# A change to a kernel

A Trainium2 kernel in raw Bass. Each change is traced through the code before it is run; then its result is given, and at the end why.

## The inputs

From the reference program:

~~~python
kernel_name = 'mk_gnn_resnorm_d4_gnn_r8_b8fc40'
~~~

The reference program's inputs, by name, type and shape:

~~~text
x: float32 [12500, 64]
src: int32 [200000]
dst: int32 [200000]
edge_attr_32: float32 [200000, 32]
edge_attr_64: float32 [200000, 64]
edge_attr_64_n2: float32 [200000, 64]
edge_attr_64_n3: float32 [200000, 64]
L0_gnn_Wq: float32 [64, 64]
L0_gnn_bq: float32 [64]
L0_gnn_Wk: float32 [64, 64]
L0_gnn_bk: float32 [64]
L0_gnn_Wv: float32 [64, 64]
L0_gnn_bv: float32 [64]
L0_gnn_Ws: float32 [64, 64]
L0_gnn_bs: float32 [64]
L0_gnn_Wg: float32 [192, 1]
L0_gnn_bg: float32 [1]
L0_gnn_ln_g: float32 [64]
L0_gnn_ln_b: float32 [64]
L0_gnn_prelu_a: float32 []
L1_gnn_W: float32 [64, 128]
L1_gnn_attn_l: float32 [2, 64]
L1_gnn_attn_r: float32 [2, 64]
L1_gnn_bn_gamma: float32 [64]
L1_gnn_bn_beta: float32 [64]
L2_gnn_W_msg: float32 [128, 64]
L2_gnn_W_q: float32 [128, 64]
L2_gnn_W_k: float32 [128, 64]
L2_gnn_W_out: float32 [64, 64]
L2_gnn_gamma: float32 [64]
L2_gnn_beta: float32 [64]
L3_gnn_msg_w1: float32 [2, 96, 64]
L3_gnn_msg_b1: float32 [2, 64]
L3_gnn_msg_w2: float32 [2, 64, 64]
L3_gnn_msg_b2: float32 [2, 64]
L3_gnn_upd_w1: float32 [128, 64]
L3_gnn_upd_b1: float32 [64]
L3_gnn_upd_w2: float32 [64, 64]
L3_gnn_upd_b2: float32 [64]
~~~

## The kernel

This version passes the check below. Parts that the changes do not touch are left out, as marked.

~~~python
from contextlib import ExitStack
import numpy as np
import concourse.bass as bass
from concourse import mybir
F32 = mybir.dt.float32
I32 = mybir.dt.int32
U32 = mybir.dt.uint32
U8 = mybir.dt.uint8
ALU = mybir.AluOpType
ACT = mybir.ActivationFunctionType
AX = mybir.AxisListType
P = 128
J = 28
G = 7
QUAD = 4
ENDS, LATE = (4, 3), 3
FD = 64
# ... lines 18 to 27 left out
def at(i, per, k):
    return i * per + k
def hold(e, sem, value, passed):
    e.wait_ge(sem, value)
    e.sem_inc(passed, 1)
def rows_of(i, b, size):
    return bass.ds(i * (2 * size) + b * size, size)
def bcast(ap, axis, n):
    a = ap.unsqueeze(axis)
    shape = list(a.shape)
    shape[axis] = n
    return a.to_broadcast(shape)
class Program:
    def __init__(self, nc, ins, out, n_nodes, real_pp, ctx):
        self.nc, self.ins, self.out, self.ctx = nc, ins, out, ctx
        self.n_nodes = n_nodes
        self.edges_pp = ins["src"].shape[1]
        self.real_pp, self.spare = real_pp, self.edges_pp - real_pp
        self.nodes_pp = ins["x"].shape[0] // P
        self.n_edges = P * self.edges_pp
        self.n_rows = P * self.nodes_pp
        self.chunks = self.edges_pp // J
# ... lines 50 to 54 left out
        self.gather_width = (2 * FD, FD, FD, P)
        def dram(name, shape, dt=F32):
            return nc.dram_tensor(name, shape, dt).ap()
        n, e = self.n_rows, self.n_edges
        self.qv_table = dram("qv_table", [n, 2 * FD])
        self.k_table = dram("k_table", [n, FD])
        self.k_edges = dram("k_edges", [e, FD])
        self.row_at = dram("row_at", [self.chunks // 2, 2 * 2 * P], U32)
        self.er_table = dram("er_table", [n, 2])
        self.er_edges = dram("er_edges", [e, 2])
        self.end_table = dram("end_table", [n, 1])
        self.x_tables = [dram(f"x_table{k}", [n, FD]) for k in (1, 2)]
        self.hidden_table = dram("hidden_table", [n, P])
        self.shape = [(4, 16), (2, 64), (1, 64), (0, 128)]
        self.width = [h * (d + 2) if h else d for h, d in self.shape]
        self.sums = [dram(f"sums{k}", [e, w]) for k, w in enumerate(self.width)]
        def keep(name, shape, dt=F32):
            return ctx.enter_context(nc.sbuf_tensor(name, shape, dt))
        self.x = keep("x_now", [P, self.nodes_pp, FD])
        self.aux = keep("aux_now", [P, self.nodes_pp, FD])
        self.same = keep("same", [P, self.edges_pp])
        self.pen = keep("pen", [P, self.edges_pp])
# ... lines 77 to 83 stand in the diff
        self.x_share = keep("x_share", [P, self.nodes_pp])
        self.mean_share = keep("mean_share", [P, self.nodes_pp])
        self.bias_share = keep("bias_share", [P, self.nodes_pp])
        self.skip_gate = keep("skip_gate", [P, self.nodes_pp])
        self.msg_bias = keep("msg_bias", [P, FD])
        self.eps = keep("eps", [P, 2])
        self.ident = keep("ident", [P, P])
        self.ones = keep("ones", [P, P])
        self.chain = keep("chain", [P, P])
        self.chain_t = keep("chain_t", [P, P])
        self.chain_pen = keep("chain_pen", [P, P])
        self.first = keep("first_dst", [P, 1])
        self.first_index = keep("first_index", [P, 1], U32)
        self.fix_from = keep("fix_from", [P, 1], U32)
        self.fix_to = keep("fix_to", [P, 1], U32)
        self.param = {}
        for name in BC:
            self.param[name] = keep("bc_" + name, [P, int(np.prod(ins[name].shape))])
        self.gate_bias = keep("gate_bias", [P, 1])
        self.slope = keep("prelu_slope", [P, 1])
        self.w_nodes = keep("w_nodes", [P, 2, 4 * FD])
        self.gate_a = keep("gate_a", [P, FD])
# ... lines 106 to 131 left out
def in_turn(groups, *stages, per=1):
    for step in range(per * (groups - 1) + max(lag for lag, _ in stages) + 1):
        for lag, stage in reversed(stages):
            g, off = divmod(step - lag, per)
            if off == 0 and 0 <= g < groups:
                stage(g)
def setup_phase(p, sems):
    nc, ins = p.nc, p.ins
    Q, T = p.find_rows // P, p.nodes_pp
    with ExitStack() as ctx:
        sb = lambda n, s, d=F32: ctx.enter_context(nc.sbuf_tensor(n, s, d))
        sem = lambda n: sems.enter_context(nc.semaphore(n))
# ... lines 144 to 187 left out
        def _(e):
# ... lines 189 to 197 left out
            e.iota(p.lim_i[:, :], pattern=[[0, 1]], base=p.edges_pp, channel_multiplier=p.edges_pp)
            e.iota(p.node_i[:, :], pattern=[[1, T]], base=0, channel_multiplier=T).then_inc(before_in, 1)
        @block.vector
        def _(e):
# ... lines 202 to 217 left out
            e.tensor_reduce(holder[:, :], reached[:, :, :], AX.X, ALU.add)
# ... lines 219 to 247 left out
def search_phase(p, sems):
    nc, ins = p.nc, p.ins
# ... lines 250 to 254 left out
    with ExitStack() as ctx:
        sb = lambda n, s, d=F32: ctx.enter_context(nc.sbuf_tensor(n, s, d))
        sem = lambda n: sems.enter_context(nc.semaphore(n))
        dst_f = sb("dst_f", [P, p.edges_pp + 1])
# ... lines 259 to 282 left out
        xt_ps = ctx.enter_context(nc.psum_tensor("xt_ps", [P, 2, QUAD, P], F32))
        proj_ps = ctx.enter_context(nc.psum_tensor("proj_ps", [P, QUAD, 2, 4 * FD], F32))
        to_pe, from_pe = sem("setup_to_pe"), sem("setup_from_pe")
        s_got = [sem(f"s_got{g}") for g in range(groups)]
        s_end, s_endst, s_last, s_shifted = sem("s_end"), sem("s_endst"), sem("s_last"), sem("s_shifted")
        s_index, s_fix = sem("s_index"), sem("s_fix")
        s_xps, s_xt = sem("s_xps"), sem("s_xt")
        s_proj, s_taken = sem("s_proj"), sem("s_taken")
        s_outst = [sem(f"s_outst{u}") for u in range(outs)]
        stored = lambda u: 32 * len(batches[u::outs])
        aside = sb("aside_numbers", [p.chunks // 2, 2 * P], U32)
        aside_f = sb("aside_f", [p.chunks // 2, 2, 2 * P])
        aside_at = sb("aside_at", [p.chunks // 2, 2, 2 * P], U32)
        s_aside, s_at, s_atst = sem("s_aside"), sem("s_at"), sem("s_atst")
        er_cleared, s_counted = sem("er_cleared"), sem("s_counted")
        s_quartered = sem("s_quartered")
        block = ctx.enter_context(nc.Block(no_gpsimd_drain=True))
        @block.sync
        def _(e):
            def late(to, of):
                e.dma_start(to, of).then_inc(p.late, 16)
                p.lates += 16
# ... lines 305 to 311 stand in the diff
            load(e, p.w1[:, :], ins["L1_gnn_W"])
            for h in range(2):
                load(e, p.w1_heads[h * FD:(h + 1) * FD, :], ins["L1_gnn_W"][:, h * FD:(h + 1) * FD])
            with nc.allow_non_contiguous_dma(reason="four short columns"):
                for k, name in enumerate("lr"):
                    load(e, p.att_cols[:, 2 * k:2 * k + 2], ins[f"L1_gnn_attn_{name}"].rearrange("h d -> d h"))
            for c in range(24, p.chunks):
                clear_chunk(p, e, c)
            column = lambda name: ins[name].unsqueeze(1)
            for k in range(2):
                for n in range(2):
                    late(p.w3_x[n * FD:(n + 1) * FD, n * P + k * FD:n * P + (k + 1) * FD],
                         ins["L3_gnn_msg_w1"][k, 0:FD, :])
                late(p.w3_msg[k * FD:(k + 1) * FD, :], ins["L3_gnn_msg_w2"][k, :, :])
            late(p.w3_um[:, :], ins["L3_gnn_upd_w1"][FD:P, :])
            late(p.w2_mk[:, 0:FD], ins["L2_gnn_W_msg"])
            late(p.w2_mk[:, FD:P], ins["L2_gnn_W_k"])
            with nc.allow_non_contiguous_dma(reason="short columns"):
                for n in range(2):
                    s = slice(n * FD, (n + 1) * FD)
                    late(p.w2_qr[s, s], ins["L2_gnn_W_q"][0:FD, :])
                    late(p.w2_qe[s, s], ins["L2_gnn_W_q"][FD:P, :])
# ... lines 334 to 337 left out
                    late(p.bn_affine[s, 0:1], column("L1_gnn_bn_gamma"))
                    late(p.bn_affine[s, 1:2], column("L1_gnn_bn_beta"))
            for k in range(2):
                e.dma_start(p.er_edges.rearrange("(p j) f -> p (j f)", p=P)[:, k * p.edges_pp:(k + 1) * p.edges_pp],
                            p.zeros[:, 0:p.edges_pp]).then_inc(er_cleared, 16)
            e.wait_ge(s_end, 1)
            e.dma_start(p.end_table.rearrange("(p t) a -> p (t a)", p=P), ends[:, :]).then_inc(s_endst, 16)
            e.wait_ge(s_at, 1)
            e.dma_start(p.row_at, aside_at.rearrange("r n f -> r (n f)")).then_inc(s_atst, 16)
            e.wait_ge(er_cleared, 32)
            e.wait_ge(p.late, p.lates)
            e.wait_ge(s_atst, 16)
        @block.gpsimd
        def _(e):
            for t in range(T):
                if t % G == 0:
                    after(e, s_counted, t // G - ring + 1)
                e.indirect_dma_start(picked[:, t % (ring * G), :], None, ins["dst_table"],
                                     bass.IndirectOffsetOnAxis(ap=p.row_u[:, t:t + 1], axis=0))\
                    .then_inc(s_got[t // G], 16)
            for u in range(outs):
                e.wait_ge(s_outst[u], stored(u))
# ... lines 360 to 366 stand in the diff
            for t in [*range(1, T), 0]:
                if t == 1:
                    e.wait_ge(s_index, 1)
                    e.wait_ge(p.k_cleared, 16 * p.chunks)
                if t == half:
                    e.wait_ge(s_endst, 16)
                    e.indirect_dma_start(fix_f[:, :], None, p.end_table,
                                         bass.IndirectOffsetOnAxis(ap=p.first_index[:, 0:1], axis=0))\
                        .then_inc(s_fix, 16)
                    e.wait_ge(s_index, 2)
                if t == 0:
                    e.wait_ge(s_index, 3)
                e.indirect_dma_start(p.k_edges, bass.IndirectOffsetOnAxis(ap=p.start_ix[:, t:t + 1], axis=0),
                                     k_all[:, t, :], None, bounds_check=p.n_edges - 1,
                                     oob_is_err=False).then_inc(p.k_sent, 16)
        @block.vector
        def _(e):
            e.memset(dst_f[:, 0:1], -1.0)
            e.wait_ge(p.dst_in, 16)
            e.tensor_copy(dst_f[:, 1:], p.dst_i[:, :])
            e.tensor_copy(p.node[:, :], p.node_i[:, :])
            e.tensor_copy(node_ps[:, :], p.node_i[:, :])
# ... lines 389 to 395 left out
            def ends_of(g):
# ... lines 397 to 401 left out
                e.tensor_reduce(count[:, now], compared[:, :, :], AX.X, ALU.add)
# ... lines 403 to 489 left out
            e.tensor_tensor(p.same[:, :], dst_f[:, 1:], dst_f[:, 0:p.edges_pp], ALU.is_equal)
# ... lines 491 to 515 left out
            for g in range(0, T, 2 * G):
# ... lines 517 to 519 left out
                e.tensor_reduce(p.skip_gate[:, g:g + 2 * G], gated, AX.X, ALU.add)
                e.drain()
            e.tensor_copy(fix_lim[:, :], p.lim_i[:, :])
            e.tensor_reduce(chained[:, :], p.chain[:, :], AX.X, ALU.max)
# ... lines 524 to 588 left out
                o, rows = b % outs, slice(8 * b, 8 * b + 2 * len(batches[b]))
                e.wait_ge(s_taken, min(2 * b + 2, len(units)))
                e.dma_start(p.qv_table.rearrange("(p t) f -> p t f", p=P)[:, rows, :],
                            qv_out[o][:, 0:2 * len(batches[b]), :]).then_inc(s_outst[o], 16)
                e.dma_start(p.k_table.rearrange("(p t) f -> p t f", p=P)[:, rows, :], k_all[:, rows, :])\
                    .then_inc(s_outst[o], 16)
            in_turn(len(batches), (0, move), (2, store))
            for u in range(outs):
                e.wait_ge(s_outst[u], stored(u))
class EdgePhase:
    def __init__(self, p, layer, ctx, gather_from, gather_into, parts=1, gathered=None, merged=False):
        nc = p.nc
        self.p, self.k = p, layer
        self.heads, self.depth = p.shape[layer]
        self.width = p.width[layer]
        self.rounds = p.chunks // 2
        self.gather_from, self.gather_into = gather_from, gather_into
        tag = f"edge{layer}"
        self.sb = lambda n, s, d=F32: ctx.enter_context(nc.sbuf_tensor(f"{tag}_{n}", s, d))
        self.ps = lambda n, s: ctx.enter_context(nc.psum_tensor(f"{tag}_{n}", s, F32))
        self.sem = lambda n: ctx.enter_context(nc.semaphore(f"{tag}_{n}"))
        h = self.heads
# ... lines 611 to 618 stand in the diff
        self.gathered = gathered if self.begun else \
            [[self.sem(f"gathered{b}_{c}") for c in range(parts)] for b in (0, 1)]
        self.alone = 2 if self.begun else 0
        self.rows_free = [self.sem(f"rows_free{b}") for b in (0, 1)]
        self.attr_free = [self.sem(f"attr_free{b}") for b in (0, 1)]
        self.ready = [self.sem(f"ready{b}") for b in (0, 1)]
        self.stored = [self.sem(f"stored{b}") for b in (0, 1)]
        self.val_free = [self.sem(f"val_free{b}") for b in (0, 1)]
        self.summed = self.sem("summed")
        self.part_summed, self.tail_ready = self.sem("part_summed"), self.sem("tail_ready")
        self.cut, self.end = 0, J
        self.passed = self.sem("passed")
        self.opening = self.alone + 1
        self.sync_helps = layer in SYNC_HELPS
        self.scalar_step = 1 if layer in SCALAR_HELPS else 2 if layer in SCALAR_HELPS_SECOND else 0
        self.taken_off = 16 * (self.sync_helps + (self.scalar_step > 0))
        wide = p.gather_width[layer]
        self.flat_from = gather_from.rearrange("n f -> (n f)").rearrange("(o n) -> o n", o=1).bitcast(U8)
        self.row_bytes = BYTES * wide
        self.first_at = 2 * P * (1 if wide == P else 0)
        assert p.gather_width[layer] in (FD, P) and gather_from.shape[1] == wide
        if self.sync_helps:
            self.sync_rows = self.sb("sync_rows", [P, wide])
            self.sync_in, self.placed, self.last_in = self.sem("sync_in"), self.sem("placed"), self.sem("last_in")
            self.at_sync, self.at_sync_in = self.sb("at_sync", [1, P], U32), self.sem("at_sync_in")
        if self.scalar_step:
            self.scalar_rows_now = self.sb("scalar_rows", [P, wide])
            self.scalar_in, self.laid, self.other_in = self.sem("scalar_in"), self.sem("laid"), self.sem("other_in")
            self.at_scalar, self.at_scalar_in = self.sb("at_scalar", [1, P], U32), self.sem("at_scalar_in")
# ... lines 648 to 650 left out
        if h:
            by_head = lambda a: a.rearrange("p (h j) -> p h j", h=h)
            self.peak = [self.sb(f"peak{b}", [P, h, J + 1]) for b in (0, 1)]
            self.weight_arg = self.sb("weight_arg", [P, h, J])
            self.decay_arg = self.sb("decay_arg", [P, h, J])
            self.merged = merged
            if self.merged:
                self.pens = by_head(self.sb("pens", [P, h * (J + 1)])[:, :])
                self.scores = by_head(self.in_bank(h * (J + 1)))
                self.pen_now, self.score = self.pens[:, :, 1:], self.scores[:, :, 1:]
                self.pen_of = lambda now: bcast(p.pen[:, now], 1, h)
                self.lag = by_head(self.in_bank(h * J))
            else:
                self.pen_now = self.in_bank(J)
                self.pen_of = lambda now: p.pen[:, now]
                self.score = by_head(self.in_bank(h * J))
                self.lag = by_head(self.in_bank(h * J))
            self.weight = by_head(self.in_bank(h * J))
            self.to_exp, self.weighed, self.decayed = self.sem("to_exp"), self.sem("weighed"), self.sem("decayed")
    def in_bank(self, n):
        at_ = self.taken_of_bank
        self.taken_of_bank += n
        assert self.taken_of_bank <= 512
        return self.bank[:, at_:at_ + n]
# ... lines 675 to 682 stand in the diff
        def store(b, now):
            e.dma_start(out[:, now, :], self.sums[b][:, :, :]).then_inc(self.stored[b], 16)
        for b in (0, 1):
            e.sem_inc(self.stored[b], 1)
            load(b, b)
        def turn(i, helped=False, helps_next=False, others=None):
# ... lines 689 to 701 stand in the diff
                    if b == 0:
                        if helped:
                            hold(e, self.placed, at(i, 16, 16), self.passed)
                        hold(e, self.at_sync_in, at(i - (self.opening - 1), 16, 16), self.passed)
                    self.fetch(e, slice(b * P // 2, (b + 1) * P // 2), self.at_sync, self.sync_rows, self.sync_in)
                hold(e, self.ready[b], at(i, 1, 1), self.passed)
                store(b, rows_of(i, b, J))
        if self.sync_helps:
            self.load_numbers(e, self.opening, 0, self.at_sync, self.at_sync_in)
            for i in range(self.opening):
                turn(i, False, i == self.opening - 1, 16 * (i + 1) if self.scalar_step else None)
            if self.scalar_step == 2:
                pairs = (self.rounds - 1 - self.opening) // 2
                assert self.opening + 2 * pairs == self.rounds - 1
                with e.Fori(0, pairs - 1) as k:
                    turn(k * 2 + self.opening, True, True, at(k, 16, 16 * (self.opening + 1)))
                    turn(k * 2 + (self.opening + 1), True, True)
                turn(self.rounds - 3, True, True, 16 * (self.opening + pairs))
                turn(self.rounds - 2, True, False)
            else:
                with e.Fori(self.opening, self.rounds - 2) as i:
# ... lines 723 to 739 left out
    def by_sync(self, i):
        return self.sync_helps and i in range(self.opening, self.rounds - 1)
# ... lines 742 to 744 left out
    def fetch(self, e, rows, numbers, to, landed):
        for first in range(rows.start, rows.stop, BATCH):
            now = slice(first, min(first + BATCH, rows.stop))
            _, starts = self.p.nc.values_load_multi_w_load_instructions(
                numbers[:, now],
                engines=[e.engine], min_val=0, max_val=self.row_bytes * (self.p.n_rows - 1),
                skip_runtime_bounds_check_because="src holds node numbers below n_nodes")
            for r, start in zip(range(now.start, now.stop), starts):
                e.dma_start(to[r:r + 1, :].bitcast(U8), self.flat_from[:, bass.ds(start, self.row_bytes)])\
                    .then_inc(landed, 16)
    def load_numbers(self, e, i, which, to, landed):
        now = slice(self.first_at + which * P, self.first_at + (which + 1) * P)
        e.dma_start(to[:, :], self.p.row_at[bass.ds(i, 1), now]).then_inc(landed, 16)
    def place(self, e, i, more):
        fetched = i - self.opening
        hold(e, self.sync_in, at(fetched, 16 * P, 16 * P), self.passed)
        if more:
            self.load_numbers(e, i + 1, 0, self.at_sync, self.at_sync_in)
        hold(e, self.rows_free[1], at(i, 1, 1), self.passed)
        e.dma_start(self.gather_into(self.buffer(i, 1)[0], J - 1), self.sync_rows[:, :]).then_inc(self.placed, 16)
    def tell_last(self, e, n):
        e.wait_ge(self.last_in, 16 * n)
        e.sem_inc(self.placed, 16)
    def tell_other(self, e, others):
        hold(e, self.other_in, others, self.scalar_passed)
        e.sem_inc(self.laid, 16)
    def lay_rows(self, e, i, n, more):
        hold(e, self.scalar_in, at(n, 16 * P, 0), self.scalar_passed)
        if more:
            self.load_numbers(e, i + self.scalar_step, 1, self.at_scalar, self.at_scalar_in)
        hold(e, self.rows_free[1], at(i, 1, 1), self.scalar_passed)
        e.dma_start(self.gather_into(self.buffer(i, 1)[0], J - 2), self.scalar_rows_now[:, :]).then_inc(self.laid, 16)
    def fetch_rows(self, e, rows, ready=None):
        if ready is not None:
            i, n, laid = ready
            if laid:
                hold(e, self.laid, at(i, 16, 16), self.scalar_passed)
            hold(e, self.at_scalar_in, at(n, 16, 16), self.scalar_passed)
# ... lines 783 to 801 left out
        quarter = P // 4
        def two(i, k, tells, lays):
            both(i, lay=(i, k, True) if lays else None, tell=None if lays else 16 * (first + 1),
                 rows=(slice(0, quarter), slice(quarter, half)), ready=(i, k, lays))
            both(i + 1, tell=tells, rows=(slice(half, half + quarter), slice(half + quarter, whole)))
        pairs = (self.rounds - 2 - first) // 2
        assert first + 2 * pairs == self.rounds - 2
        two(first, 0, 16 * (first + 2), False)
        with e.Fori(1, pairs) as k:
            two(k * 2 + first, k, at(k, 16, 16 * (first + 2)), True)
        both(self.rounds - 2, lay=(self.rounds - 2, pairs, False))
    def store_cut(self, e):
        first, out = (2 * self.rounds - 1) * J, self.p.sums[self.k].rearrange("(p j) f -> p j f", p=P)
        e.wait_ge(self.cut_laid, 1)
        e.dma_start(out[:, first:first + self.cut, :], self.sums[1][:, 0:self.cut, :]).then_inc(self.stored[1], 16)
    def all_stored(self, b):
        return 16 * (self.rounds + (1 if b and self.cut else 0)) + 1
    def gpsimd(self, e):
        for b in (0, 1):
            e.sem_inc(self.rows_free[b], 1)
        done = self.p.begun if self.begun else 0
        for i in range(self.rounds):
# ... lines 824 to 832 stand in the diff
                        e.wait_ge(self.rows_free[b], i + 1)
                last = self.p.last if n == self.p.chunks - 1 else J
                for j in range(last):
                    aside = b == 1 and n < self.p.chunks - 1
                    last_alone = aside and self.sync_helps and j == J - 1
# ... lines 838 to 843 stand in the diff
                                         bass.IndirectOffsetOnAxis(ap=now[:, j:j + 1], axis=0))\
                        .then_inc(landed, 16)
    def buffer(self, i, b):
        if not self.begun:
            return b, (i, 1, 1)
# ... lines 849 to 855 stand in the diff
            spare = min(max((c + 1) * J // self.parts - self.p.last, 0), J // self.parts)
            if spare < J // self.parts:
                e.wait_ge(self.gathered[u][c], (times * per + more) * columns - 16 * spare)
            return
        off = self.taken_off
        if c < self.parts - 1 or not off:
            e.wait_ge(self.gathered[u][c], at(times, per * columns, more * columns))
            return
        if not self.begun:
            e.wait_ge(self.gathered[u][c], at(i, columns - off * b, columns - off * b))
# ... lines 866 to 880 stand in the diff
            self.wait_part(e, i, b, c)
    def wait_attrs(self, e, i, b, n):
        e.wait_ge(self.attr_in[b], at(i, 16 * n, 16 * n))
    def values(self, b):
        h, d = self.heads, self.depth
        return self.val[b][:, :, 1:].rearrange("p (h d) j -> p h d j", h=h)[:, :, 0:d, :]
    def weights(self, b):
        h, d = self.heads, self.depth
        return self.val[b][:, :, 1:].rearrange("p (h d) j -> p h d j", h=h)[:, :, d, :]
    def clear_carries(self, e):
        for b in (0, 1):
            e.sem_inc(self.val_free[b], 1)
        e.memset(self.val[1][:, :, J], 0.0)
        if self.heads:
            e.memset(self.peak[1][:, :, J], FAR)
            if self.merged:
                e.memset(self.pens[:, :, 0], FAR)
        e.drain()
    def carry_values(self, e, i, b):
        e.wait_ge(self.val_free[b], at(i, 1, 1))
        e.tensor_copy(self.val[b][:, :, 0], self.val[1 - b][:, :, J])
        if self.heads and self.merged:
# ... lines 903 to 908 left out
    def running_softmax(self, e, i, b, first=0, end=J):
        h, peak, score, now = self.heads, self.peak[b], self.score, slice(first, end)
# ... lines 911 to 917 left out
        for n in range(0 if self.merged and whole else h):
            e.tensor_tensor_scan(out=peak[:, n, 1 + first:1 + end], data0=pen, data1=score[:, n, now],
                                 initial=peak[:, n, first:first + 1], op0=ALU.add, op1=ALU.max)
        e.drain()
        e.tensor_tensor(self.weight_arg[:, :, now], score[:, :, now], peak[:, :, 1 + first:1 + end], ALU.subtract)
# ... lines 923 to 927 left out
    def exponentials(self, e, i, b, decay, more=None):
        now = slice(0, J) if more is None else self.columns(more)
        weights = self.weights(b) if more is None else self.by_head(self.part(more))[:, :, self.depth, :]
# ... lines 931 to 937 left out
    def wait_weights(self, e, i, b, more=0):
        e.wait_ge(self.weighed, at(i, 2, 1 + b + more))
    def wait_decay(self, e, i, b, more=0):
        e.wait_ge(self.decayed, at(i, 2, 1 + b + more))
    def columns(self, more):
# ... lines 943 to 961 left out
        now = self.part(more)[:, first:first + n, :].rearrange("p f j -> p (f j)")
# ... lines 963 to 965 left out
        now = self.val[b][:, first:first + n, :].rearrange("p f j -> p (f j)")
# ... lines 967 to 1002 left out
class Chained:
    def __init__(self, ph, peaks_ps, turned_ps, sums_ps):
        self.ph, self.h, self.d, self.n = ph, ph.heads, ph.depth, ph.summed_rows
# ... lines 1006 to 1021 left out
    def gpsimd(self, e, drained=False):
        ph = self.ph
# ... lines 1024 to 1028 left out
        e.indirect_dma_start(self.row[:, :], None, table,
                             bass.IndirectOffsetOnAxis(ap=ph.p.fix_from[:, 0:1], axis=0)).then_inc(self.got, 16)
        e.wait_ge(self.fixed, 1)
        e.indirect_dma_start(table, bass.IndirectOffsetOnAxis(ap=ph.p.fix_to[:, 0:1], axis=0),
# ... lines 1033 to 1035 left out
    def vector(self, e):
        ph, p, h, n = self.ph, self.ph.p, self.h, self.n
# ... lines 1038 to 1049 left out
        e.tensor_reduce(self.reach[:, :], self.wide[:, :, :], AX.X, ALU.max)
# ... lines 1051 to 1093 left out
def edge_phase_0(p):
    nc = p.nc
    rows = 17
    with ExitStack() as ctx:
        tiles = p.qv_tiles
        ph = EdgePhase(p, 0, ctx, p.qv_table, lambda b, j: tiles[b][:, j, :], J // QUAD, p.qv_gathered,
                       merged=True)
# ... lines 1101 to 1107 left out
        product = ph.sb("product", [P, FD, J])
        k_turned, k_used = ph.sem("k_turned"), ph.sem("k_used")
        first_in, x_again = ph.sem("first_in"), ph.sem("x_again")
        ph.split = 2 * rows
        ph.end = -(-p.last // QUAD) * QUAD
        ph.cut, ph.cut_laid, cut_summed = ph.end - 2 * QUAD, ph.sem("cut_laid"), ph.sem("cut_summed")
# ... lines 1114 to 1131 left out
        def _(e):
# ... lines 1133 to 1137 left out
            def chunks(i, both=(0, 1)):
                for b in both:
# ... lines 1140 to 1142 left out
                    for half in (0, 1):
# ... lines 1144 to 1156 left out
                        e.tensor_tensor(product[:, 32 * half:32 * half + 32, :], k_ps[:, :, 1:],
                                        q[:, 32 * half:32 * half + 32, :], ALU.mult)
                        e.drain()
                    e.tensor_reduce(ph.score, product.rearrange("p (h d) j -> p h j d", h=4), AX.X, ALU.add)
# ... lines 1161 to 1178 left out
            def part_of_last(more):
                i, now = ph.rounds - 1, ph.columns(more)
# ... lines 1181 to 1183 left out
                e.tensor_tensor(product[:, :, now], k_rows[:, :, 1 + now.start:1 + now.stop],
                                rows_now[:, now, 0:FD].rearrange("p j f -> p f j"), ALU.mult)
                e.drain()
                e.tensor_reduce(ph.score[:, :, now], product[:, :, now].rearrange("p (h d) j -> p h j d", h=4),
                                AX.X, ALU.add)
# ... lines 1189 to 1216 left out
        def _(e):
            def turn_k(i, b, k):
                e.wait_ge(k_used, at(i, 2, k + 1))
                ph.wait_attrs(e, i if k < 2 else i + 1, b, 1)
                same = p.same[:, bass.ds(i * (2 * J) + k * J, J)]
# ... lines 1222 to 1226 left out
            def both(i, lay=None, tell=None, rows=None, ready=None):
                if lay:
                    ph.lay_rows(e, *lay)
                for b in (0, 1):
# ... lines 1231 to 1235 left out
                    if b == 0 and tell is not None:
# ... lines 1237 to 1250 left out
def edge_phase_1(p):
    nc = p.nc
    rows = 17
    with ExitStack() as ctx:
        g = [ctx.enter_context(nc.sbuf_tensor(f"g{b}", [P, J, FD], F32)) for b in (0, 1)]
        ph = EdgePhase(p, 1, ctx, p.x_tables[0], lambda b, j: g[b][:, j, :], J // QUAD)
        bond = [ph.sb(f"bond{b}", [P, J, FD]) for b in (0, 1)]
        product = ph.sb("product", [P, J, 2, FD])
# ... lines 1259 to 1267 left out
        er = ph.sb("er", [P, p.edges_pp, 2])
        er_in, same_laid = ph.sem("er_in"), ph.sem("same_laid")
        same = bond_banks.rearrange("p n f -> p (n f)")[:, 0:p.edges_pp]
        ph.split = FD + 1 + 17
        ph.end = -(-p.last // QUAD) * QUAD
        ph.cut, ph.cut_laid, cut_summed = ph.end - 3 * QUAD, ph.sem("cut_laid"), ph.sem("cut_summed")
# ... lines 1274 to 1287 left out
        def _(e):
# ... lines 1289 to 1297 left out
            def logits(i, b, begin, end):
# ... lines 1299 to 1307 left out
                e.tensor_tensor(product[:, now, :, :], bcast(g[b][:, now, :], 2, 2),
                                bcast(attn_l, 1, end - begin), ALU.mult)
                e.drain()
                e.tensor_reduce(dots[:, :, now], product[:, now, :, :].rearrange("p j h d -> p h j d"), AX.X, ALU.add)
                e.drain()
            def chunks(i, both=(0, 1), pieces=((0, J),)):
                for b in both:
# ... lines 1315 to 1321 left out
                    e.tensor_tensor(ph.score, damped, joint[:, :, :], ALU.max)
# ... lines 1323 to 1337 left out
            def part_of_last(more):
                i, now = ph.rounds - 1, ph.columns(more)
# ... lines 1340 to 1344 left out
                e.tensor_tensor(product[:, now, :, :], bcast(rows_now, 2, 2), bcast(attn_l, 1, n_now), ALU.mult)
                e.drain()
                e.tensor_reduce(dots[:, :, now], product[:, now, :, :].rearrange("p j h d -> p h j d"), AX.X, ALU.add)
                e.drain()
                columns = slice((2 * i + 1) * J + now.start, (2 * i + 1) * J + now.stop)
                e.tensor_tensor(joint[:, :, now], dots[:, :, now], er[:, columns, :].rearrange("p j h -> p h j"), ALU.add)
# ... lines 1351 to 1353 left out
                e.tensor_tensor(ph.score[:, :, now], damped[:, :, now], joint[:, :, now], ALU.max)
# ... lines 1355 to 1384 left out
        def _(e):
# ... lines 1386 to 1392 left out
            def both(i, lay=None, tell=None, rows=None, ready=None):
                if lay:
                    ph.lay_rows(e, *lay)
                for b in (0, 1):
# ... lines 1397 to 1401 left out
                    if b == 0 and tell is not None:
                        ph.tell_other(e, tell)
            ph.scalar_rounds(e, both)
            i = ph.rounds - 1
            ph.exponentials(e, i, 0, decay)
            lay_bond(i, 1, 1)
            ph.lay_out(e, i, 0)
            ph.exponentials(e, i, 1, cut_decay(0), 0)
            e.wait_ge(cut_summed, 1)
            ph.lay_out_cut(e, lambda to, of: e.activation(to, of, ACT.Copy))
            ph.exponentials(e, i, 1, cut_decay(1), 1)
            ph.lay_out_first(e)
            chained.scalar(e)
def edge_phase_2(p):
    nc = p.nc
    quads = J // QUAD
    per = 2 * quads
    rows = 13
    with ExitStack() as ctx:
        se = [ctx.enter_context(nc.sbuf_tensor(f"se{b}", [P, J, P], F32)) for b in (0, 1)]
        ph = EdgePhase(p, 2, ctx, p.x_tables[1], lambda b, j: se[b][:, j, 0:FD], quads)
        eh = [ph.sb(f"eh{b}", [P, J, FD]) for b in (0, 1)]
        qr = [ph.sb(f"qr{b}", [P, J, FD]) for b in (0, 1)]
        qe = [ph.sb(f"qe{b}", [P, J, FD]) for b in (0, 1)]
        se_t = [ph.sb(f"se_t{u}", [P, QUAD, P]) for u in (0, 1)]
# ... lines 1427 to 1433 stand in the diff
        ps = lambda n: ctx.enter_context(nc.psum_tensor(n, [P, QUAD, P], F32))
        se_ps = [ps(f"se_ps{u}") for u in (0, 1)]
        q_ps = [ps(f"q_ps{u}") for u in (0, 1)]
        mk_ps = [ps(f"mk_ps{u}") for u in (0, 1)]
        joined = ph.sem("joined")
        turned = ph.sem("turned")
        moved = ph.sem("moved")
        multiplied = ph.sem("multiplied")
        taken = ph.sem("taken")
        scored = ph.sem("scored")
        msg_free = ph.sem("msg_free")
        ph.split = 3 * rows
        ph.end = -(-p.last // QUAD) * QUAD
        ph.cut, ph.cut_laid, cut_summed = ph.end - 2 * QUAD, ph.sem("cut_laid"), ph.sem("cut_summed")
        def cut_decay(more):
            wide = 1 + (ph.end - ph.cut if more else ph.cut)
            flat = decay.rearrange("p h f j -> p h (f j)")[:, :, 0:rows * wide]
            return flat.rearrange("p h (f j) -> p h f j", j=wide)
        bank = lambda tile: tile.rearrange("p n f -> p (n f)")
        chained = Chained(ph, bank(se_ps[0]), bank(se_ps[1]), bank(q_ps[0]))
        block = ctx.enter_context(nc.Block(no_gpsimd_drain=True))
        @block.sync
# ... lines 1456 to 1463 left out
        def _(e):
# ... lines 1465 to 1481 left out
            def multiply(i, b, c):
# ... lines 1483 to 1487 left out
                for j in range(QUAD):
                    e.matmul(mk_ps[u][:, j, :], se_t[u][:, j, :], p.w2_mk[:, :], start=True, stop=True)
# ... lines 1490 to 1511 left out
        def _(e):
# ... lines 1513 to 1521 left out
            def take(i, b, c):
# ... lines 1523 to 1526 left out
                e.activation(q_now[u][:, :, :], qo_ps[:, :, :].rearrange("p a (c f) -> p (a c) f", c=2),
                             ACT.Copy)
                e.activation(msg[:, QUAD * c:QUAD * (c + 1), :], mk_ps[u][:, :, 0:FD], ACT.Copy)\
# ... lines 1530 to 1562 left out
        def _(e):
            ph.clear_carries(e)
            kept = decay[:, 0, :, :].rearrange("p f j -> p (f j)")
            x_share, beta = kept[:, 0:p.nodes_pp], kept[:, p.nodes_pp:p.nodes_pp + FD]
            e.tensor_copy(x_share, p.x_share[:, :])
            e.tensor_copy(beta, p.param["L2_gnn_beta"][:, :])
            e.drain()
            e.tensor_tensor(p.aux[:, :, :], p.x[:, :, :], bcast(x_share, 2, FD), ALU.mult)
            e.drain()
            shifts = [tile.rearrange("p n (u f) -> p (n u) f", u=2) for tile in mk_ps]
            for k, first in enumerate(range(0, p.nodes_pp, 2 * QUAD)):
                now = slice(first, min(first + 2 * QUAD, p.nodes_pp))
                n, shift = now.stop - now.start, shifts[k % 2]
                e.tensor_tensor(shift[:, 0:n, :], bcast(beta, 1, n), bcast(p.live[:, now], 2, FD), ALU.mult)
                e.drain()
                e.tensor_tensor(p.aux[:, now, :], p.aux[:, now, :], shift[:, 0:n, :], ALU.add)
            e.drain()
            e.memset(decay[:, :, :, 0], 0.0)
            e.drain()
            e.sem_inc(scored, 2)
            e.sem_inc(msg_free, 1)
            def weigh(i, b, c):
                n = b * quads + c
# ... lines 1586 to 1596 stand in the diff
                e.drain()
                e.tensor_scalar(ph.score, score[:, :, :], 0.125, None, ALU.mult)
                ph.carry_values(e, i, b)
                ph.running_softmax(e, i, b)
                ph.wait_decay(e, i, b)
                e.tensor_tensor(ph.values(b)[:, 0, :, :], msg[:, :, :].rearrange("p j d -> p d j"),
                                bcast(ph.weight[:, 0, :], 1, FD), ALU.mult)
                e.drain().then_inc(msg_free, 1)
                for part in range(5):
                    ph.scan_rows(e, b, rows * part, rows, decay[:, 0, :, :])
                e.drain().then_inc(ph.summed, 1)
            def part_of_last(more):
                i, now = ph.rounds - 1, ph.columns(more)
                for c in range(now.start // QUAD, now.stop // QUAD):
                    weigh(i, 1, c)
                e.drain()
                e.tensor_scalar(ph.score[:, :, now], score[:, :, now], 0.125, None, ALU.mult)
                e.memset(cut_decay(more)[:, :, :, 0], 0.0)
                ph.carry_part(e, i, more)
                ph.running_softmax(e, i, 1, now.start, now.stop)
                ph.wait_decay(e, i, 1, more)
                e.tensor_tensor(ph.by_head(ph.part(more))[:, 0, 0:FD, :], msg[:, now, :].rearrange("p j d -> p d j"),
# ... lines 1619 to 1633 left out
def edge_phase_3(p):
    nc = p.nc
    quads = J // QUAD
    with ExitStack() as ctx:
        g = [ctx.enter_context(nc.sbuf_tensor(f"hidden{b}", [P, J, P], F32)) for b in (0, 1)]
        ph = EdgePhase(p, 3, ctx, p.hidden_table, lambda b, j: g[b][:, j, :], quads)
# ... lines 1640 to 1646 left out
        ph.split = 4 * 16
        ph.end = -(-p.last // QUAD) * QUAD
        ph.cut, ph.cut_laid = ph.end - 2 * QUAD, ph.sem("cut_laid")
# ... lines 1650 to 1673 left out
        def _(e):
# ... lines 1675 to 1678 left out
            def both(i, lay=None, tell=None, rows=None, ready=None):
                if lay:
                    ph.lay_rows(e, *lay)
                for b in (0, 1):
# ... lines 1683 to 1689 left out
                    if b == 0 and tell is not None:
# ... lines 1691 to 1695 left out
            for more in (0, 1):
                now = ph.columns(more)
# ... lines 1698 to 1702 left out
        def _(e):
# ... lines 1704 to 1730 left out
            for more in (0, 1):
                now, keep = ph.columns(more), cut_mask(more)
# ... lines 1733 to 1750 left out
class NodePhase:
    def __init__(self, p, layer, ctx, ends=(G,)):
# ... lines 1753 to 1759 left out
        self.sb = lambda n, s, d=F32: ctx.enter_context(nc.sbuf_tensor(f"{tag}_{n}", s, d))
        self.sem = lambda n: ctx.enter_context(nc.semaphore(f"{tag}_{n}"))
        self.ps = lambda n, s: ctx.enter_context(nc.psum_tensor(f"{tag}_{n}", s, F32))
        self.rows = self.sb("rows", [P, T, p.width[layer]])
        self.gathered = [self.sem(f"gathered{g}") for g in range(self.groups)]
# ... lines 1765 to 1778 left out
    def gather(self, e):
        for g in range(self.groups):
            for t in range(self.first[g], self.first[g] + self.sizes[g]):
                e.indirect_dma_start(self.rows[:, t, :], None, self.p.sums[self.layer],
                                     bass.IndirectOffsetOnAxis(ap=self.p.end_index[:, t:t + 1], axis=0))\
                    .then_inc(self.gathered[g], 16)
    def wait_gathered(self, e, g):
        e.wait_ge(self.gathered[g], 16 * self.sizes[g])
# ... lines 1787 to 1791 left out
        now, share = self.now(g), self.share
# ... lines 1793 to 1798 left out
class Norm:
    def __init__(self, ph, name, square):
        self.ph, self.square = ph, square
        sem = lambda n: ph.sem(f"{name}_{n}")
# ... lines 1803 to 1811 left out
    def sum_squares(self, e, g):
        now = self.ph.now(g)
        e.wait_ge(self.from_square, g + 1)
        e.tensor_reduce(self.ph.var[:, now], self.square[:, now, 0:FD], AX.X, ALU.add).then_inc(self.to_root, 1)
# ... lines 1816 to 1820 left out
        now = self.ph.now(g)
# ... lines 1822 to 1826 left out
    def turn_over(self, e, g, live=None):
# ... lines 1828 to 1831 left out
        if live is not None:
# ... lines 1833 to 1841 left out
def centre(e, a, mean):
    e.tensor_reduce(mean, a, AX.X, ALU.add)
# ... lines 1844 to 1848 left out
        self.ph, self.wide, self.cols = ph, wide, cols
# ... lines 1850 to 1853 left out
        sem = lambda n: ph.sem(f"{name}_{n}")
# ... lines 1855 to 1866 left out
        to, wide, n = self.tile_t[g % 2], self.wide, self.ph.sizes[g]
# ... lines 1868 to 1883 left out
    def __init__(self, ph, name, banks=None, sizes=None):
        self.ph, self.sizes = ph, sizes or ph.sizes
# ... lines 1886 to 1888 left out
        sem = lambda n: ph.sem(f"{name}_{n}")
# ... lines 1890 to 1919 left out
def node_phase_0(p):
    nc = p.nc
    T = p.nodes_pp
    with ExitStack() as ctx:
        ph = NodePhase(p, 0, ctx)
# ... lines 1925 to 1949 left out
        def _(e):
            ph.gather(e)
            for t in range(T):
                if t % G == 0:
                    e.wait_ge(er_ready, t // G + 1)
                e.indirect_dma_start(p.er_edges, bass.IndirectOffsetOnAxis(ap=p.start_ix[:, t:t + 1], axis=0),
# ... lines 1956 to 1958 left out
            e.indirect_dma_start(first_er[:, :], None, p.er_table,
                                 bass.IndirectOffsetOnAxis(ap=p.first_index[:, 0:1], axis=0))\
# ... lines 1961 to 1999 left out
        def _(e):
# ... lines 2001 to 2004 left out
            def aggregate(g):
# ... lines 2006 to 2014 left out
                e.tensor_reduce(gate[:, now], d, AX.X, ALU.add)
# ... lines 2016 to 2056 left out
def node_phase_1(p):
# ... lines 2058 to 2061 left out
    with ExitStack() as ctx:
        ph = NodePhase(p, 1, ctx, ENDS)
# ... lines 2064 to 2138 left out
            def keep(g):
                e.wait_ge(done, g + 1)
                one = firsts[g]
                e.activation(held[:, g, 0:one, :], h_ps[g % 2][:, 0:one, :], ACT.Copy).then_inc(kept, 1)
# ... lines 2143 to 2154 left out
        def _(e):
# ... lines 2156 to 2176 left out
            def count(g):
# ... lines 2178 to 2180 left out
                if g in unpaired:
                    e.bn_stats(stats[0:FD, groups + unpaired.index(g), :], held[0:FD, g, two, :])
# ... lines 2183 to 2225 left out
        ph = NodePhase(p, 2, ctx, ENDS)
# ... lines 2227 to 2356 left out
def node_phase_3(p):
    nc = p.nc
    T = p.nodes_pp
    with ExitStack() as ctx:
        ph = NodePhase(p, 3, ctx, ENDS)
# ... lines 2362 to 2414 left out
        def _(e):
# ... lines 2416 to 2420 left out
            e.tensor_reduce(row_mean[:, 0:1], b2[:, :], AX.X, ALU.add)
            for s in (slice(0, FD), slice(FD, P)):
                e.tensor_reduce(row_mean[s, 1:2], p.w3_upd2[s, s], AX.X, ALU.add)
# ... lines 2424 to 2466 left out
def gnn_program(nc, ins, out, n_nodes, real_pp):
    with ExitStack() as top:
        p = Program(nc, ins, out, n_nodes, real_pp, top)
        with nc.reset_on_exit(), ExitStack() as sems:
# ... lines 2471 to 2477 left out
            with ExitStack() as early:
                early_sb = lambda n, s, d=F32: early.enter_context(nc.sbuf_tensor(n, s, d))
                p.zeros = early_sb("zeros", [P, J * FD])
                p.dst_i = early_sb("dst_i", [P, p.edges_pp], I32)
                p.node_i = early_sb("node_i", [P, p.nodes_pp], I32)
                p.lim_i = early_sb("lim_i", [P, 1], I32)
                p.before = early_sb("before", [P, P])
# ... lines 2485 to 2487 left out
                p.row_u = early_sb("found_row_u", [P, p.nodes_pp], U32)
# ... lines 2489 to 2508 left out
def laid_out(inputs, edges_pp, real_pp, nodes_pp, find):
    n_nodes, n_edges = inputs["x"].shape[0], inputs["src"].shape[0]
    arrays = {}
    def spread(a, spare):
        full = np.full((P * real_pp, *a.shape[1:]), spare, a.dtype)
        full[:n_edges] = a
        wide = np.full((P, edges_pp, *a.shape[1:]), spare, a.dtype)
        wide[:, :real_pp] = full.reshape(P, real_pp, *a.shape[1:])
        return wide
    for name, a in inputs.items():
# ... lines 2519 to 2522 left out
        elif name == "edge_attr_32":
            full = spread(a, 0).reshape(P, edges_pp // J, J // QUAD, QUAD, a.shape[1])
            full = np.ascontiguousarray(full.transpose(1, 3, 4, 2, 0)).reshape(edges_pp // J * P, J // QUAD * P)
        elif name in ("src", "dst") or name.startswith("edge_attr"):
# ... lines 2527 to 2532 left out
    arrays["src"] = arrays["src"].view(np.uint32)
    ends = arrays["src"].reshape(P, edges_pp // (2 * J), 2 * J)[:, :, [2 * J - 1, 2 * J - 2]]
    arrays["src_aside"] = np.ascontiguousarray(ends.transpose(1, 2, 0)).reshape(edges_pp // (2 * J), 2 * P)
    return arrays
def kernel(**inputs):
    import concourse.bacc as bacc
    from concourse.bass_utils import run_bass_kernel_spmd
    n_nodes, n_edges = inputs["x"].shape[0], inputs["src"].shape[0]
    real_pp = -(-n_edges // P)
    edges_pp = -(-real_pp // (2 * J)) * 2 * J
    nodes_pp = -(-(n_nodes + 1) // (P * 2 * G)) * 2 * G
    arrays = laid_out(inputs, edges_pp, real_pp, nodes_pp, (P * HEADS, edges_pp // HEADS))
# ... lines 2545 to 2551 left out
~~~

## The check

Each version is built for the chip and then run in the instruction-level simulator with its race detector on. The run must end, and the outputs must be finite and agree with the reference within bounds. A version can fail by a data race, a semaphore race, a deadlock, NaN or inf, wrong values, a read of memory that it has not written, or a refusal by the build. The simulator fills memory that was never written with NaN and refuses most reads of bytes that still belong to an earlier tile.

## Change 1, to the kernel above

~~~diff
--- before.py
+++ after.py
@@ -77,7 +77,7 @@
         self.node = keep("node_number", [P, self.nodes_pp])
         self.end_index = keep("end_index", [P, self.nodes_pp + 2 * G], U32)
         self.start_ix = keep("start_ix", [P, self.nodes_pp], U32)
-        self.first_src = keep("first_src", [P, 3 * J], U32)
+        self.src = keep("src_now", [P, self.edges_pp], U32)
         self.live = keep("live", [P, self.nodes_pp])
         self.real = keep("real", [P, self.nodes_pp])
         self.degree = keep("degree", [P, self.nodes_pp])
@@ -305,7 +305,7 @@
             load = lambda e, to, of: load_weight(p, e, to, of)
             for c in range(8, 24):
                 clear_chunk(p, e, c)
-            load(e, p.first_src[:, :], ins["src"][:, 0:3 * J])
+            load(e, p.src[:, :], ins["src"][:, :])
             e.dma_start(aside[:, :], ins["src_aside"]).then_inc(s_aside, 16)
             load(e, p.gate_bias[:, :], ins["L0_gnn_bg"].partition_broadcast(P))
             load(e, p.slope[:, :], ins["L0_gnn_prelu_a"].partition_broadcast(P))
@@ -360,7 +360,7 @@
             e.wait_ge(p.loaded, p.loads)
             for n in range(p.begun):
                 e.indirect_dma_start(p.qv_tiles[n // J][:, n % J, :], None, p.qv_table,
-                                     bass.IndirectOffsetOnAxis(ap=p.first_src[:, n:n + 1], axis=0))\
+                                     bass.IndirectOffsetOnAxis(ap=p.src[:, n:n + 1], axis=0))\
                     .then_inc(p.qv_gathered[n // J][n % J // QUAD], 16)
             e.indirect_dma_start(firsts[:, :], None, p.k_table,
                                  bass.IndirectOffsetOnAxis(ap=p.first_index[:, 0:1], axis=0)).then_inc(p.k_first, 16)
@@ -611,8 +611,6 @@
         self.summed_rows = h * (self.depth + 1) if h else self.depth
         self.val = [self.sb(f"val{b}", [P, self.summed_rows, J + 1]) for b in (0, 1)]
         self.sums = [self.sb(f"sums{b}", [P, J, self.width]) for b in (0, 1)]
-        self.index = [self.sb(f"ix{b}", [P, J], U32) for b in (0, 1)]
-        self.index_in = [self.sem(f"index_in{b}") for b in (0, 1)]
         self.attr_in = [self.sem(f"attr_in{b}") for b in (0, 1)]
         self.parts = parts
         self.begun = gathered is not None
@@ -675,8 +673,6 @@
     def sync(self, e, attrs, size=J):
         p = self.p
         out = p.sums[self.k].rearrange("(p j) f -> p j f", p=P)
-        def load_index(b, now):
-            e.dma_start(self.index[b][:, :], p.ins["src"][:, now]).then_inc(self.index_in[b], 16)
         def load(b, n):
             for tiles, of in attrs:
                 e.dma_start(tiles[b], of[:, bass.ds(n * size, size), :]).then_inc(self.attr_in[b], 16)
@@ -689,13 +685,8 @@
             if helped:
                 self.place(e, i, helps_next)
             for b in (0, 1):
-                for c in range(self.parts):
-                    self.wait_part(e, i, b, c, placed=False)
                 if b and self.sync_helps and not helped:
                     self.tell_last(e, i + 1)
-                if b and others is not None:
-                    hold(e, self.other_in, others, self.passed)
-                load_index(b, bass.ds(i * (2 * J) + (2 + b) * J, J))
                 hold(e, self.attr_free[b], at(i, 1, 1), self.passed)
                 load(b, i * 2 + (2 + b))
                 if helps_next:
@@ -824,9 +815,8 @@
             for b in (0, 1):
                 n = 2 * i + b
                 u = self.buffer(i, b)[0]
-                now = self.index[b][:, :] if n >= len(self.gathered) else self.p.first_src[:, n * J:(n + 1) * J]
+                now = self.p.src[:, n * J:(n + 1) * J]
                 if n >= len(self.gathered):
-                    e.wait_ge(self.index_in[b], 16 * i)
                     if self.begun and n in (3, 4):
                         e.wait_ge(self.rows_free[1 - b], 2)
                     else:
@@ -838,6 +828,10 @@
                     other_alone = aside and self.scalar_step > 0 and j == J - 2
                     if J * n + j < done or (last_alone and self.by_sync(i)) or (other_alone and self.by_scalar(i)):
                         continue
+                    if last_alone and i:
+                        e.wait_ge(self.placed, 16 * i)
+                    if other_alone and i:
+                        e.wait_ge(self.laid, 16 * i)
                     landed = self.last_in if last_alone else self.other_in if other_alone else \
                         self.gathered[u][j * self.parts // J]
                     e.indirect_dma_start(self.gather_into(u, j), None, self.gather_from,
@@ -849,7 +843,7 @@
         if isinstance(i, int) and i < 2:
             return ((0, (0, 0, 1)), (1, (0, 0, 1)), (2, (0, 0, 1)), (0, (0, 0, 2)))[2 * i + b]
         return 1 - b, (i, 1, b)
-    def wait_part(self, e, i, b, c, placed=True):
+    def wait_part(self, e, i, b, c):
         u, (times, per, more) = self.buffer(i, b)
         columns = 16 * J // self.parts
         if isinstance(i, int) and (i, b) == (self.rounds - 1, 1):
@@ -866,15 +860,10 @@
         elif isinstance(i, int) and i < 2:
             e.wait_ge(self.gathered[u][c], (columns, columns - off, columns, 2 * columns - off)[2 * i + b])
         else:
-            more = columns if b else -off
-            if placed:
-                e.wait_ge(self.gathered[u][c], at(i, columns - off * b, more))
-            else:
-                hold(e, self.gathered[u][c - 1], at(i, columns, columns * b), self.passed)
-                hold(e, self.gathered[u][c], at(i, columns - off * b, more), self.passed)
-        if b and placed and self.sync_helps:
+            e.wait_ge(self.gathered[u][c], at(i, columns - off * b, columns if b else -off))
+        if b and self.sync_helps:
             e.wait_ge(self.placed, at(i, 16, 16))
-        if b and placed and self.scalar_step:
+        if b and self.scalar_step:
             e.wait_ge(self.laid, at(i, 16, 16))
     def wait_gathered(self, e, i, b):
         for c in range(self.parts):
@@ -1427,7 +1416,7 @@
         q_t = [ph.sb(f"q_t{u}", [P, QUAD, P]) for u in (0, 1)]
         q_now = [ph.sb(f"q_now{u}", [P, QUAD, FD]) for u in (0, 1)]
         msg = ph.sb("msg", [P, J, FD])
-        product = ph.sb("product", [P, J, FD])
+        product = [ph.sb(f"product{u}", [P, QUAD, FD]) for u in (0, 1)]
         score = ph.sb("score", [P, 1, J])
         decay = ph.in_bank(rows * (J + 1)).rearrange("p (h f j) -> p h f j", h=1, f=rows)
         qo_ps = ctx.enter_context(nc.psum_tensor("qo_ps", [P, 2, P], F32))
@@ -1586,11 +1575,11 @@
                 u = n % 2
                 e.wait_ge(taken, at(i, per, n + 3))
                 now = slice(QUAD * c, QUAD * (c + 1))
-                e.tensor_tensor(product[:, now, :], mk_ps[u][:, :, FD:], q_now[u][:, :, :], ALU.mult)
+                e.tensor_tensor(product[u][:, :, :], mk_ps[u][:, :, FD:], q_now[u][:, :, :], ALU.mult)
                 e.scalar_tensor_tensor(msg[:, now, :], mk_ps[u][:, :, 0:FD], 0.01, msg[:, now, :],
                                        ALU.mult, ALU.max).then_inc(scored, 1)
                 e.drain()
-                e.tensor_reduce(score[:, 0, now], product[:, now, :], AX.X, ALU.add)
+                e.tensor_reduce(score[:, 0, now], product[u][:, :, :], AX.X, ALU.add)
             def chunk(i, b):
                 for c in range(quads):
                     weigh(i, b, c)
~~~

### Trace

1. Hunks in order.
 - `first_src` [P, 3*J] becomes `src` [P, edges_pp], U32.
 - Its load now reads all of `ins["src"]`.
 - The begun gathers take offsets from `p.src`.
 - `index` tiles and `index_in` semaphores go.
 - `load_index` goes.
 - `turn` loses its `wait_part` loop, the hold on `other_in`, and the index load.
 - `gpsimd` takes `now` from `p.src`, drops the `index_in` wait, and adds waits on `placed` and `laid`.
 - `wait_part` loses its `placed` flag and the `hold` branch.
 - Layer 2's `product` becomes two [P, QUAD, FD] tiles, with new indices in `weigh`.

2. Who writes `p.src` before the first read? `load(e, p.src[:, :], ins["src"][:, :])` on sync, through the same `load_weight` as before. Gpsimd runs `e.wait_ge(p.loaded, p.loads)` before the first begun gather, and all edge-phase gathers come later on that queue. `self.edges_pp = ins["src"].shape[1]`, so shapes agree. The slice for the last chunk, n = chunks-1, is columns (chunks-1)*28 to chunks*28 = edges_pp: in bounds. Nothing writes the tile again, so no write-after-read hazard replaces the one `index` had.

3. Space. Per partition, `src` costs 4*edges_pp and frees 3*28*4 = 336 bytes. Each edge phase frees 2*28*4 = 224. Layer 2's product falls from 28*64*4 = 7168 to 2*4*64*4 = 2048, freeing 5120 more. Layer 2 therefore does not grow while 4*edges_pp ≤ 5680, that is edges_pp ≤ 1420. Many tiles are in left-out lines, so the totals of the other phases cannot be formed.

4. Removed from sync: waits on every `gathered[u][c]`, on `other_in`, and an increment of `passed` for some. Their visible purpose was to keep `index[b]` until its gathers had read it. Did they also keep two generations of one `gathered` semaphore apart? The Trainium skill's DMA page says two DMAs in flight on one semaphore can make a cumulative wait pass early. For a buffer pair, chunk 2i+b waits `rows_free[b] >= i+1`, starting from 1, so the previous chunk in that buffer has been used by a consumer, which waits its parts first.
 With three buffers (layer 0): chunk 3 goes to buffer 0 after `rows_free[0] >= 2` (chunk 0 done); chunk 4 to buffer 1 after `rows_free[1] >= 2` (chunk 1 done); chunk 5 to buffer 0 after `rows_free[1] >= 3` (chunk 3 done); chunk 6 to buffer 1 after `rows_free[0] >= 4` (chunk 4 done). Each matches `buffer`, so reuse is ordered without sync. The `rows_free` increments themselves are in left-out lines.

5. Is `last_in` still safe? Gpsimd issues a last row only for i < opening, since `by_sync` covers opening to rounds-2 and `aside` excludes the final chunk. With opening = 1 there is one such row and no wait. With opening = 3 the rows are in rounds 0, 1, 2. In round 1, chunk 3 waits only for chunk 0, so chunk 1's last row could still be in flight; now `e.wait_ge(self.placed, 16 * i)` asks for 16. That comes from `tell_last(1)`, which follows `last_in >= 16`. Round 2 asks for 32, from `tell_last(2)`. The next increment, to 48, needs the very gather behind the wait, so no other increment can meet it.

6. `other_in` likewise. Round i waits `laid >= 16*i`. Each round adds 16, by `lay_rows` or by `tell_other`. A `lay_rows` copy of round i is waited by `hold(e, self.laid, at(i, 16, 16), ...)` in `fetch_rows` before the `tell_other` of round i+1, so the two do not mix. The following 16 for a gpsimd round depends on the gather now being issued. The removed hold on sync is thereby covered on the issuing engine.

7. Can the added waits close a cycle? Layer 0, chunk 3, j = 26 and 27: `laid >= 16` comes from scalar's round 0 after its b = 0 part; `placed >= 16` needs sync's turn 0, b = 0: `attr_free[0] >= 1`, `ready[0] >= 1`, then `last_in >= 16`. All rest on chunks 0 and 1, already issued. Round 2, chunk 5: `placed >= 32` needs turn 0 finished (chunk 1, complete with both 16s), then chunk 2's `ready[0] >= 2`, then `last_in >= 32` from chunk 3. All were issued earlier on gpsimd. In a middle round i, `laid >= 16*i` concerns round i-1, and `rows_free[1] >= i+1` already stood behind a consumer that waited it. No cycle appears.

8. Do the attributes exist? `placed` is made under `sync_helps`, and `last_alone` requires it; `laid` is made under `scalar_step`, and `other_alone` requires that. In `wait_part`, the kept expression `columns if b else -off` equals the former `more`, so consumers wait for the same values.

9. Sync's other work without the removed waits: `place` still holds `sync_in` and `rows_free[1]`; `fetch` into `sync_rows` still follows the hold on `placed`; attribute loads still follow `attr_free`; stores follow `ready`. `passed` receives fewer increments; no printed line waits on it, and the left-out lines cannot be judged.

10. Layer 2's `product`. `weigh(n)`: multiply writes `product[u]`, the second operation, `e.drain()`, reduce reads `product[u]`. Could the multiply of n+2 overwrite it while reduce n reads? Between them stands the drain inside `weigh(n+1)`. Parity runs through the chunk edge: n = 6 uses tile 0, n = 7 tile 1; n = 13 uses tile 1 and next round's n = 0 tile 0. `part_of_last` starts at c = 0 for the first cut (n = 7) and keeps alternating. Shapes are [P, 4, 64] on both sides, reduced to [P, 4] in `score[:, 0, now]`. One input is in PSUM (`mk_ps`) and one in SBUF (`q_now`), as before, which the engine allows.

11. Weighing. The riskiest accesses are the gpsimd gathers that now run ahead of sync, on `last_in` and `other_in`; the two new `wait_ge` lines close them, and `rows_free` closes the tile and `gathered` reuse. Remaining doubt: space, and unseen uses of `passed` or the index tiles. The forecast is a pass.

Verdict before the run: it passes the check (chance of passing: 80 in 100).

### Result

The version passed the check. It also gave the right result on a Trainium2 chip.

## Why change 1 passed

A near version failed with a semaphore race:

~~~text
SemaphoreRace: Pool (I-3722) increments semaphore 194:edge0_other_in from 16 to 32 and is not ordered after Activation (I-8492)'s wait for it >= 16, which can be met by Pool (I-3553) (incremented it to 16) and also by this update: on hardware the wait may pass after either.
~~~

From that version to this one:

~~~diff
--- before.py
+++ after.py
@@ -829,4 +829,8 @@
                     if J * n + j < done or (last_alone and self.by_sync(i)) or (other_alone and self.by_scalar(i)):
                         continue
+                    if last_alone and i:
+                        e.wait_ge(self.placed, 16 * i)
+                    if other_alone and i:
+                        e.wait_ge(self.laid, 16 * i)
                     landed = self.last_in if last_alone else self.other_in if other_alone else \
                         self.gathered[u][j * self.parts // J]
~~~

The weakest place is the pair of private counters `other_in` and `last_in`. Each aside row that Pool gathers in a later round raises the same semaphore again, and the change removes sync's `hold(e, self.other_in, others, self.passed)` and the `index_in` wait, which came after it on the path to the next gather.

The near version lacks only the two new waits. Its message names Pool raising `edge0_other_in` from 16 to 32 without order after Activation's wait for 16. Likely this is round 1's row, chunk 3, column 26, against `tell_other`.

Here Pool first executes `e.wait_ge(self.laid, 16 * i)`. In round 1 that asks for 16, which Activation adds by `e.sem_inc(self.laid, 16)` only after its hold on `other_in` has passed. So the increment to 32 follows the wait for 16. `placed` does the same for `last_in` through `tell_last`; the message says nothing of that pair.

The deciding rule lies behind the message: a later increment must be ordered after a wait it could also meet, or after the increments that the wait counted. The Trainium skill's DMA page gives the hardware ground, since completions of a second DMA in flight can fill a shared count.

In the kernel before the change the printed protection is sync's hold, then the index load, then Pool's `index_in` wait; that chain puts the next increment after the ones that Activation's wait counts, which is enough.

The trace in hindsight. Step 6 decided it, with step 5 for the twin counter; step 6 names the removed hold and the wait that replaces it. The round values 16, 32 and 48, the buffer order of chunks 3 to 6, and the 5680 bytes all recount. Steps 3, 4, 6, 7 and 9 lean in part on left-out lines: space totals, `rows_free` increments, `by_scalar`, the consumers and readers of `passed`. Step 10 takes the first column of the first cut as 0 without a printed definition. The pass settles the doubts about space and about leftover uses of the index tiles; the chip run gave the right result as well.

To carry over. When a change removes a wait or a load that spaced out DMAs sharing one cumulative semaphore, check that the issuing engine still waits for something each waiter signals after passing its own wait, or for the completion of the DMAs that the wait counts.
